# Reordering the hand-over from the last pair's attention to the mixture-of-experts feed-forward, with a new split of squaring across engines

A Trainium2 kernel in raw Bass, reviewed for correctness before it was run.

## The reference

~~~python
import numpy as np
import jax
import jax.numpy as jnp
def _softmax(x, axis=-1):
    return jax.nn.softmax(x, axis=axis)
def _gelu(x):
    return jax.nn.gelu(x, approximate=True)
def _silu(x):
    return jax.nn.silu(x)
def _sigmoid(x):
    return jax.nn.sigmoid(x)
def _layernorm(x, axis=-1, eps=1e-05):
    m = jnp.mean(x, axis=axis, keepdims=True)
    v = jnp.var(x, axis=axis, keepdims=True)
    return (x - m) / jnp.sqrt(v + eps)
def _scatter_add(tgt, idx, src, axis=0):
    return tgt.at[idx].add(src)
def _segment_sum(src, seg, n):
    return jax.ops.segment_sum(src, seg, n)
kernel_name = 'mk_decoder_preln_d1_seqx_r8_90b70a'
def setup_inputs(seed: int=0):
    np.random.seed(seed)
    _w = jnp.asarray
    def _rec_inputs():
        import jax
        import jax.numpy as jnp
        _rk = jax.random.key(seed)
        x = -0.0003929 + 0.9999 * jax.random.normal(jax.random.fold_in(_rk, 1), (8, 56, 128), jnp.float32)
        _lenS = 56 - jax.random.randint(jax.random.fold_in(_rk, 7), (8,), 0, max(1, 56 // 4) + 1, jnp.int32)
        _lenS2 = 1500 - jax.random.randint(jax.random.fold_in(_rk, 8), (8,), 0, max(1, 1500 // 4) + 1, jnp.int32)
        _ctx_1024P = jax.random.normal(jax.random.fold_in(_rk, 11), (8, 16, 128), jnp.float32)
        _ctx_1024c = jax.random.dirichlet(jax.random.fold_in(_rk, 511), 0.3 * jnp.ones((16,), jnp.float32), (8, 1500))
        _ctx_1024t = jnp.einsum('bsk,bkd->bsd', _ctx_1024c, _ctx_1024P)
        _ctx_1024t = _ctx_1024t * jax.lax.rsqrt(jnp.mean(jnp.square(_ctx_1024t)) + 1e-12) * 0.953939
        ctx_1024 = 2.81802e-05 + 1.00001 * (_ctx_1024t + 0.3 * jax.random.normal(jax.random.fold_in(_rk, 611), (8, 1500, 128), jnp.float32))
        return (x, ctx_1024)
    x, ctx_1024 = _rec_inputs()
    def _L0_attn_setup():
        import jax, jax.numpy as jnp
        import numpy as np
        N_EMBD = 128
        N_HEAD = 16
        HEAD_DIM = N_EMBD // N_HEAD
        KV_RANK = 32
        Q_RANK = 64
        ROPE_DIM = 32
        B, T = (2, 256)
        EPS = 1e-06
        def _rope_tables(T, dim):
            inv_freq = 1.0 / 10000.0 ** (np.arange(0, dim, 2, dtype=np.float32) / dim)
            t = np.arange(T, dtype=np.float32)
            freqs = np.outer(t, inv_freq)
            emb = np.concatenate([freqs, freqs], -1)
            return (jnp.asarray(np.cos(emb)), jnp.asarray(np.sin(emb)))
        def _apply_rope(x, cos, sin):
            d2 = x.shape[-1] // 2
            x1, x2 = (x[..., :d2], x[..., d2:])
            rot = jnp.concatenate([-x2, x1], axis=-1)
            return x * cos[None, None, :, :] + rot * sin[None, None, :, :]
        key = jax.random.key(seed)
        ks = jax.random.split(key, 10)
        def w(k, fan_in, fan_out):
            return jax.random.normal(k, (fan_in, fan_out), dtype=jnp.float32) * fan_in ** (-0.5)
        return {'x': jax.random.normal(ks[0], (B, T, N_EMBD), dtype=jnp.float32), 'W_kv': w(ks[1], N_EMBD, KV_RANK), 'g_kv': jnp.ones((KV_RANK,), dtype=jnp.float32), 'W_kdec': w(ks[2], KV_RANK, N_HEAD * HEAD_DIM), 'W_vdec': w(ks[3], KV_RANK, N_HEAD * HEAD_DIM), 'W_q': w(ks[4], N_EMBD, Q_RANK), 'W_qdec': w(ks[5], Q_RANK, N_HEAD * HEAD_DIM), 'W_krope': w(ks[6], N_EMBD, N_HEAD * ROPE_DIM), 'W_qrope': w(ks[7], Q_RANK, N_HEAD * ROPE_DIM), 'W_o': w(ks[8], N_HEAD * HEAD_DIM, N_EMBD)}
    _L0_attn_all = _L0_attn_setup()
    _L0_attn_in = {k: v for k, v in _L0_attn_all.items() if k in ('W_kv', 'g_kv', 'W_kdec', 'W_vdec', 'W_q', 'W_qdec', 'W_krope', 'W_qrope', 'W_o')}
    del _L0_attn_all
    def _L0_xattn_setup():
        import jax, jax.numpy as jnp
        import numpy as np
        import math
        B, L, D = (4, 512, 128)
        M = 32
        EPS = 1e-06
        key = jax.random.key(seed)
        kq, kk, kv, kp = jax.random.split(key, 4)
        Q = jax.random.normal(kq, (B, L, D), dtype=jnp.float32)
        K = jax.random.normal(kk, (B, L, D), dtype=jnp.float32)
        V = jax.random.normal(kv, (B, L, D), dtype=jnp.float32)
        projection = jax.random.normal(kp, (M, D), dtype=jnp.float32)
        return {'Q': Q, 'K': K, 'V': V, 'projection': projection}
    _L0_xattn_all = _L0_xattn_setup()
    _L0_xattn_in = {k: v for k, v in _L0_xattn_all.items() if k in ('projection',)}
    del _L0_xattn_all
    def _L0_ffn_setup():
        import jax, jax.numpy as jnp
        import numpy as np
        B, T, D, H, E, TOPK = (2, 256, 128, 512, 8, 2)
        def sq_relu(x):
            return jnp.square(jax.nn.relu(x))
        key = jax.random.key(seed)
        ks = jax.random.split(key, 6)
        s = 0.02
        return {'x': jax.random.normal(ks[0], (B, T, D), dtype=jnp.float32), 'W_router': jax.random.normal(ks[1], (D, E), dtype=jnp.float32) * s, 'W_up': jax.random.normal(ks[2], (E, D, H), dtype=jnp.float32) * s, 'W_down': jax.random.normal(ks[3], (E, H, D), dtype=jnp.float32) * s, 'W_sh_up': jax.random.normal(ks[4], (D, H), dtype=jnp.float32) * s, 'W_sh_down': jax.random.normal(ks[5], (H, D), dtype=jnp.float32) * s}
    _L0_ffn_all = _L0_ffn_setup()
    _L0_ffn_in = {k: v for k, v in _L0_ffn_all.items() if k in ('W_router', 'W_up', 'W_down', 'W_sh_up', 'W_sh_down')}
    del _L0_ffn_all
    return {'x': x, 'ctx_1024': ctx_1024, 'L0_attn_W_kv': _L0_attn_in['W_kv'], 'L0_attn_g_kv': _L0_attn_in['g_kv'], 'L0_attn_W_kdec': _L0_attn_in['W_kdec'], 'L0_attn_W_vdec': _L0_attn_in['W_vdec'], 'L0_attn_W_q': _L0_attn_in['W_q'], 'L0_attn_W_qdec': _L0_attn_in['W_qdec'], 'L0_attn_W_krope': _L0_attn_in['W_krope'], 'L0_attn_W_qrope': _L0_attn_in['W_qrope'], 'L0_attn_W_o': _L0_attn_in['W_o'], 'L0_xattn_projection': _L0_xattn_in['projection'], 'L0_ffn_W_router': _L0_ffn_in['W_router'], 'L0_ffn_W_up': _L0_ffn_in['W_up'], 'L0_ffn_W_down': _L0_ffn_in['W_down'], 'L0_ffn_W_sh_up': _L0_ffn_in['W_sh_up'], 'L0_ffn_W_sh_down': _L0_ffn_in['W_sh_down']}
def reference(x, ctx_1024, L0_attn_W_kv, L0_attn_g_kv, L0_attn_W_kdec, L0_attn_W_vdec, L0_attn_W_q, L0_attn_W_qdec, L0_attn_W_krope, L0_attn_W_qrope, L0_attn_W_o, L0_xattn_projection, L0_ffn_W_router, L0_ffn_W_up, L0_ffn_W_down, L0_ffn_W_sh_up, L0_ffn_W_sh_down):
    import jax
    import jax.numpy as jnp
    def _L0_attn_ref(x, W_kv, g_kv, W_kdec, W_vdec, W_q, W_qdec, W_krope, W_qrope, W_o):
        import jax, jax.numpy as jnp
        import numpy as np
        N_EMBD = 128
        N_HEAD = 16
        HEAD_DIM = N_EMBD // N_HEAD
        KV_RANK = 32
        Q_RANK = 64
        ROPE_DIM = 32
        B, T = (2, 256)
        EPS = 1e-06
        def _rope_tables(T, dim):
            inv_freq = 1.0 / 10000.0 ** (np.arange(0, dim, 2, dtype=np.float32) / dim)
            t = np.arange(T, dtype=np.float32)
            freqs = np.outer(t, inv_freq)
            emb = np.concatenate([freqs, freqs], -1)
            return (jnp.asarray(np.cos(emb)), jnp.asarray(np.sin(emb)))
        def _apply_rope(x, cos, sin):
            d2 = x.shape[-1] // 2
            x1, x2 = (x[..., :d2], x[..., d2:])
            rot = jnp.concatenate([-x2, x1], axis=-1)
            return x * cos[None, None, :, :] + rot * sin[None, None, :, :]
        Bx, Tx, C = x.shape
        kv_c = x @ W_kv
        kv_c = kv_c * jax.lax.rsqrt(jnp.mean(kv_c * kv_c, axis=-1, keepdims=True) + EPS) * g_kv
        q_c = x @ W_q
        def heads(y, d):
            return y.reshape(Bx, Tx, N_HEAD, d).transpose(0, 2, 1, 3)
        k_content = heads(kv_c @ W_kdec, HEAD_DIM)
        v = heads(kv_c @ W_vdec, HEAD_DIM)
        q_content = heads(q_c @ W_qdec, HEAD_DIM)
        k_rope = heads(x @ W_krope, ROPE_DIM)
        q_rope = heads(q_c @ W_qrope, ROPE_DIM)
        cos, sin = _rope_tables(Tx, ROPE_DIM)
        q_rope = _apply_rope(q_rope, cos, sin)
        k_rope = _apply_rope(k_rope, cos, sin)
        q = jnp.concatenate([q_content, q_rope], axis=-1)
        k = jnp.concatenate([k_content, k_rope], axis=-1)
        scale = 1.0 / jnp.sqrt(jnp.float32(q.shape[-1]))
        scores = jnp.einsum('bhqd,bhkd->bhqk', q, k) * scale
        causal = jnp.tril(jnp.ones((Tx, Tx), dtype=bool))
        scores = jnp.where(causal[None, None], scores, jnp.float32(-jnp.inf))
        attn = jax.nn.softmax(scores, axis=-1)
        out = jnp.einsum('bhqk,bhkd->bhqd', attn, v)
        out = out.transpose(0, 2, 1, 3).reshape(Bx, Tx, N_HEAD * HEAD_DIM)
        return out @ W_o
    def _L0_xattn_ref(Q, K, V, projection):
        import jax, jax.numpy as jnp
        import numpy as np
        import math
        B, L, D = (4, 512, 128)
        M = 32
        EPS = 1e-06
        d_model = Q.shape[-1]
        m = projection.shape[0]
        inv_sqrt_d = 1.0 / math.sqrt(d_model)
        rf_q = jnp.exp(jnp.einsum('bld,md->blm', Q * inv_sqrt_d, projection)) / math.sqrt(m)
        rf_k = jnp.exp(jnp.einsum('bld,md->blm', K * inv_sqrt_d, projection))
        KV = jnp.einsum('blm,bld->bmd', rf_k, V)
        Z = jnp.sum(rf_k, axis=1)
        out = jnp.einsum('blm,bmd->bld', rf_q, KV)
        normalizer = jnp.einsum('blm,bm->bl', rf_q, Z) + EPS
        return out / normalizer[..., None]
    def _L0_ffn_ref(x, W_router, W_up, W_down, W_sh_up, W_sh_down):
        import jax, jax.numpy as jnp
        import numpy as np
        B, T, D, H, E, TOPK = (2, 256, 128, 512, 8, 2)
        def sq_relu(x):
            return jnp.square(jax.nn.relu(x))
        Bb, Tt, Dd = x.shape
        x_flat = x.reshape(-1, Dd)
        N = x_flat.shape[0]
        logits = x_flat @ W_router
        probs = jax.nn.sigmoid(logits)
        topk_probs, topk_idx = jax.lax.top_k(probs, TOPK)
        topk_probs = topk_probs / (jnp.sum(topk_probs, axis=-1, keepdims=True) + 1e-06)
        combine = jnp.zeros((N, E), dtype=x.dtype).at[jnp.arange(N)[:, None], topk_idx].add(topk_probs)
        out = sq_relu(x_flat @ W_sh_up) @ W_sh_down
        for e in range(E):
            h = sq_relu(x_flat @ W_up[e])
            out = out + combine[:, e:e + 1] * (h @ W_down[e])
        return out.reshape(Bb, Tt, Dd)
    x = x + _L0_attn_ref(_layernorm(x, axis=-1), L0_attn_W_kv, L0_attn_g_kv, L0_attn_W_kdec, L0_attn_W_vdec, L0_attn_W_q, L0_attn_W_qdec, L0_attn_W_krope, L0_attn_W_qrope, L0_attn_W_o)
    x = x + _L0_xattn_ref(_layernorm(x, axis=-1), ctx_1024, ctx_1024, L0_xattn_projection)
    x = x + _L0_ffn_ref(_layernorm(x, axis=-1), L0_ffn_W_router, L0_ffn_W_up, L0_ffn_W_down, L0_ffn_W_sh_up, L0_ffn_W_sh_down)
    return x
_drawn_inputs = setup_inputs
def setup_inputs(seed=0):
    import zlib
    import numpy as np
    out = dict(_drawn_inputs(seed))
    spreads = {'L0_attn_g_kv': (1.0, 0.2)}
    factors = {'L0_ffn_W_router': 3.853,
     'L0_ffn_W_up': 3.716,
     'L0_ffn_W_down': 3.391,
     'L0_ffn_W_sh_up': 3.259,
     'L0_ffn_W_sh_down': 2.92}
    for name, (base, spread) in spreads.items():
        noise = np.random.default_rng([zlib.crc32(name.encode()), seed]).standard_normal(out[name].shape)
        drawn = base * np.exp(spread * noise) if base else spread * noise
        out[name] = jnp.asarray(drawn.astype(out[name].dtype))
    for name, factor in factors.items():
        out[name] = (out[name] * factor).astype(out[name].dtype)
    return out
~~~

## The kernel before

This version passed the check below.

Parts that the change does not touch are left out, as marked.

~~~python
from contextlib import ExitStack
import concourse.bass as bass
from concourse import mybir
import numpy as np
F32 = mybir.dt.float32
F32R = mybir.dt.float32r
U32 = mybir.dt.uint32
ALU = mybir.AluOpType
ACT = mybir.ActivationFunctionType
AX_X = mybir.AxisListType.X
B, T, D = 8, 56, 128
H, HD, RD = 16, 8, 32
KVR, QR = 32, 64
L, M = 1500, 32
E, HID = 8, 512
LN_EPS, RMS_EPS, XN_EPS, TOPK_EPS = 1e-5, 1e-6, 1e-6, 1e-6
SLOT = 64
PAIRS = B // 2
QK = HD + RD
HP = H // 2
VW = HD + 1
NT = B * T
GR = 4
CT = -(-L // 128)
GL = CT * 32
CW = D + 2
RING = 3
CHUNKS = HID // 128
NCH = (E + 1) * CHUNKS
PIECE = 6
NPC = NCH // PIECE
PPP = 2 * NPC // PAIRS
AHEAD = 3
NSP = NCH - CHUNKS
DONE = (B - 2) * T
LATE = 3
LATE_AT = (8, 13, 21)
SQUARED = (3, 4, 5, 6)
WARM = 2
WARM_YT = 1
WARM_RFQ, WARM_Y3 = 2, 2
NEG = -3.0e38
W128 = dict(xpad=PAIRS * 128, ident=128, wkv=KVR, wq=QR, proj=M, krope=H * RD, wo=D, router=E, mask=T, cos=RD, sin=RD, iota=E)
COL = {}
for _k, _n in W128.items():
    COL[_k] = (sum(v for v in list(W128.values())[:len(COL)]), _n)
N_X = W128["xpad"]
N_A = N_X + sum(W128[k] for k in ("ident", "wkv", "wq", "proj"))
N_W = sum(W128.values())
def decoder_layer(nc, pack128, wqcat, pack32, ctx_nat, ctx_tr, w_up, w_down, share, out):
    with ExitStack() as stack:
        def sb(name, shape, dt=F32):
            return stack.enter_context(nc.sbuf_tensor(name, shape, dt))
        def sem(name):
            return stack.enter_context(nc.semaphore(name))
# ... lines 56 to 63 left out
        wuh, wul = sb("wuh", [128, NCH, 128], F32R), sb("wul", [128, NCH, 128], F32R)
        wdh, wdl = sb("wdh", [128, NSP, 128], F32R), sb("wdl", [128, NSP, 128], F32R)
        wde = sb("wde", [128, CHUNKS, 128])
        stats = sb("stats", [128, 3, PAIRS, 6])
        mv = sb("mv", [128, 3, PAIRS, 2])
# ... lines 69 to 111 left out
        RA = stack.enter_context(nc.psum_tensor("RA", [128, 2, 512], F32))
        RB = stack.enter_context(nc.psum_tensor("RB", [128, 2, 512], F32))
        M0 = stack.enter_context(nc.psum_tensor("M0", [128, 512], F32))
        X0 = stack.enter_context(nc.psum_tensor("X0", [128, 512], F32))
        C0 = stack.enter_context(nc.psum_tensor("C0", [128, 512], F32))
        K0 = stack.enter_context(nc.psum_tensor("K0", [128, 512], F32))
# ... lines 118 to 123 left out
        accv = acc[:, :, 0:T]
        he = craw[:, (E + 4) * NT:(E + 4) * NT + CHUNKS * B * SLOT].rearrange("p (k b t) -> p k b t", k=CHUNKS, b=B)
        fin = y1
        rt0q = [a[:, :, :].rearrange("p q (g d) -> p (q g) d", g=4) for a in (x2, y3T)]
        kvt, kvsq, kvn = (x1[:, k, :].rearrange("p (q d) -> p q d", q=PAIRS) for k in range(3))
        ctxn = craw[:, RING * GR * GL:].rearrange("p (r d) -> p r d", r=RING)
        ctxtv = craw[:, 0:RING * GR * GL].rearrange("p (r g t) -> p r g t", r=RING, g=GR)
        ubank = [RA[:, 0, :], RA[:, 1, :], RB[:, 0, :], RB[:, 1, :], M0[:, :]]
        UB = len(ubank)
        obank = [C0[:, :], K0[:, :]]
        def on_pool(c):
            return c % 8 in (1, 3, 7) and c < NSP - 1
        def in_bank(c):
            return AHEAD <= c < NSP and not on_pool(c)
        def full(c, t):
            return ubank[c % UB][:, t] if in_bank(c) else hf[:, c % 4, t]
        def nth(c):
            return c + AHEAD
        def piece(n):
            return n if n < AHEAD else n - AHEAD
        def span(n):
            return slice(0, DONE) if n < AHEAD else slice(DONE, NT) if piece(n) < AHEAD else slice(0, NT)
        def low_count(n):
            return sum(on_pool(piece(k)) == on_pool(piece(n)) for k in range(n + 1))
        def wait_low(engine, n):
            engine.wait_ge(S["hlp"] if on_pool(piece(n)) else S["hlv"], low_count(n))
        def products(n):
            return n + 1 - sum(piece(k) in SQUARED for k in range(n + 1))
        def wait_full(engine, n):
            c = piece(n)
            if c in SQUARED:
                engine.wait_ge(S["sq"], SQUARED.index(c) + 1)
            else:
                engine.wait_ge(S["h"], products(n))
        def pieces(k):
            j = k % NPC
            return slice(j * PIECE, min((j + 1) * PIECE, NCH if k < NPC else NSP))
        def raw(k):
            at_k = pieces(k)
            return wraw[:, k % 2, 0:at_k.stop - at_k.start, :]
        def tiles(b):
            return ctxn[:, b % RING, :].rearrange("p (j d) -> p j d", j=CT)
        def col(name):
            a, n = COL[name]
# ... lines 168 to 175 left out
        s_w = [sem("s_w0"), sem("s_w1")]
        names = """pads ones qcT qcp qTv ln_stat ln_mean ln_eps ln_pow y1 yT qc kvtok kvcp kvsq kvss kvms kvpow kvn kvtp kvnT v vv
            pq kr pk rq rc rk qadd kadd qtp ktp qT kT sc idm smx sub prb ptp pT pv rsum atn atp atT wo x1 y2 y2tp y2T
            pj rfqp rfq xo den drec x2 y3 y3tp y3T y3l cs rf rft ck kvs wh wl lg en one prbs topv topx topf dsum drc selc cmb
            cmtp cT up rl h sq hh hlv hlp dn ot acc0 accp ftp base fin""".split()
        S = {n: sem("s_" + n) for n in names}
        block = stack.enter_context(nc.Block())
# ... lines 183 to 224 left out
        def _(pe):
            def slots(a, b):
                return a[:, b // 2, (b % 2) * SLOT:(b % 2) * SLOT + SLOT]
            def ctx_scores(b):
                pe.wait_ge(s_ct[b % RING], 16 * (b // RING + 1))
                if b >= 1:
# ... lines 231 to 234 left out
            def ctx_sums(b):
                pe.wait_ge(S["rft"], b + 1)
                pe.wait_ge(s_cn[b % RING], 16 * (b // RING + 1))
                if b >= 1:
                    pe.wait_ge(S["kvs"], b)
                for j in range(CT):
                    g = j % GR
                    mm = pe.matmul(K0[M * g:M * (g + 1), 0:D + 1], rft[:, b % 2, j, :], tiles(b)[:, j, 0:D + 1],
                                   start=(j < GR), stop=(j >= CT - GR))
                mm.then_inc(S["ck"], 1)
            def keep_warm(n, bank=K0):
                for _ in range(n):
                    pe.matmul(bank[:, 0:128], ident, ident, start=True, stop=True)
# ... lines 248 to 329 left out
            def heads_turned(p):
                pe.wait_ge(S["atn"], p + 1)
                pe.transpose(M0[:, 144:272], at[:, :, :].rearrange("p h d -> p (h d)"), ident).then_inc(S["atp"], 1)
            def attn_out(p):
                pe.wait_ge(S["atT"], p + 1)
                pe.matmul(M0[:, 272:400], atT[:, :], col("wo"), start=True, stop=True).then_inc(S["wo"], 1)
            def y2_transpose(p):
                pe.wait_ge(S["y2"], p + 1)
                if p >= 1:
                    pe.wait_ge(S["y3T"], 2 * p)
                pe.transpose(X0[:, 0:128], y2[:, :], ident).then_inc(S["y2tp"], 1)
            def query_features(p):
                pe.wait_ge(S["y2T"], p + 1)
                pe.wait_ge(S["pj"], 2)
                pe.matmul(X0[:, 128:256], proj4[:, :, :].rearrange("p g m -> p (g m)"), y2T[:, :], start=True, stop=True).then_inc(S["rfqp"], 1)
            def cross_out(p):
                pe.wait_ge(S["rfq"], p + 1)
                pe.wait_ge(S["kvs"], 2 * p + 2)
                for i in range(2):
                    mm = pe.matmul(X0[i * SLOT:(i + 1) * SLOT, 256:256 + D + 1], rfq[:, i * SLOT:(i + 1) * SLOT],
                                   kvs[:, 2 * p + i, :], start=True, stop=True)
                mm.then_inc(S["xo"], 1)
            def y3_transpose(p):
                pe.wait_ge(S["y3"], p + 1)
                pe.transpose(X0[:, 0:128], y3[:, :], ident).then_inc(S["y3tp"], 1)
            pe.wait_ge(S["pads"], 1)
            for _ in range(WARM):
# ... lines 357 to 415 left out
            probabilities_turned(0)
            ctx_scores(1)
            for p in range(1, PAIRS):
                more = p < PAIRS - 1
# ... lines 420 to 423 left out
                if more:
# ... lines 425 to 427 left out
                    if p >= 2:
                        y3_transpose(p - 2)
                    ctx_sums(2 * p - 1)
                    ctx_scores(2 * p)
                    masked_scores(p)
                    y2_transpose(p - 1)
                    ctx_sums(2 * p)
                    ctx_scores(2 * p + 1)
                    query_features(p - 1)
                    queries(p + 1)
                    probabilities_turned(p)
                    cross_out(p - 1)
                else:
                    ctx_sums(2 * p - 1)
                    attn_out(p - 1)
                    y3_transpose(p - 2)
                    masked_scores(p)
                    ctx_scores(2 * p)
                    y2_transpose(p - 1)
                    query_features(p - 1)
                    ctx_scores(2 * p + 1)
                    probabilities_turned(p)
                    cross_out(p - 1)
                    ctx_sums(2 * p)
            attend(PAIRS - 1)
            y3_transpose(PAIRS - 2)
            ctx_sums(B - 1)
            heads_turned(PAIRS - 1)
            attn_out(PAIRS - 1)
            def product_high(bank, wh, wl, xh, first):
                pe.matmul(bank, wh, xh, start=first, stop=False)
                pe.matmul(bank, wl, xh, start=False, stop=False)
            def product_low(bank, wh, xl, last):
                return pe.matmul(bank, wh, xl, start=False, stop=last)
            def tokens(a, b0, b1):
                return a.rearrange("p q (i t) -> p (q i) t", i=2)[:, b0:b1, 0:T]
            def up_high(c, b0, b1):
                if c % PIECE == 0:
                    pe.wait_ge(S["wl"], c // PIECE + 1)
                product_high(ubank[c % UB][:, b0 * T:b1 * T], wuh[:, c, :], wul[:, c, :], tokens(y3h[:, :, :], b0, b1), True)
            def up_low(c, b0, b1):
                return product_low(ubank[c % UB][:, b0 * T:b1 * T], wuh[:, c, :], tokens(y3l[:, :, :], b0, b1), True)
            def up(c):
                if c >= UB:
                    if in_bank(c - UB):
                        wait_low(pe, nth(c - UB))
                    elif c - UB in SQUARED:
                        pe.wait_ge(S["rl"], nth(c - UB) + 1)
                    else:
                        pe.wait_ge(S["h"], products(nth(c - UB)))
                up_high(c, 0, B)
                up_low(c, 0, B).then_inc(S["up"], 1)
            def router(p):
                return pe.matmul(M0[:, p * E:(p + 1) * E], y3T[:, p, :], col("router"), start=True, stop=True)
            def down(n):
                c, t = piece(n), span(n)
                e, j = divmod(c, CHUNKS)
                if j == 0 and e >= 2:
                    pe.wait_ge(S["acc0"], 1) if e == 2 else pe.wait_ge(S["ot"], e - 2)
                if c % PIECE == 0:
                    pe.wait_ge(S["wl"], NPC + c // PIECE + 1)
                pe.wait_ge(S["hh"], n + 1)
                bank = obank[e % 2][:, t]
                last = j == CHUNKS - 1
                product_high(bank, wdh[:, c, :], wdl[:, c, :], hh[:, c % 4, t], j == 0 and n != nth(0))
                wait_low(pe, n)
                mm = product_low(bank, wdh[:, c, :], hl[:, c % 4, t], last)
                if n >= AHEAD:
                    mm.then_inc(S["dn"], 1)
            p, done = PAIRS - 1, B - 2
            for c in range(4):
                up_high(c, 0, done)
            pe.wait_ge(S["y3l"], p)
            for c in range(4):
                mm = up_low(c, 0, done)
                if c < AHEAD:
                    mm.then_inc(S["up"], 1)
            y2_transpose(p)
            for q in range(p):
                router(q)
            query_features(p)
            pe.wait_ge(S["kvs"], B)
            keep_warm(WARM_RFQ)
            cross_out(p)
            for n in range(AHEAD - 1):
                down(n)
            keep_warm(WARM_Y3)
            y3_transpose(p)
            down(AHEAD - 1)
            pe.wait_ge(S["y3T"], 2 * PAIRS)
            router(p).then_inc(S["lg"], 1)
            for c in range(4):
                up_high(c, done, B)
                if c == 0:
                    pe.wait_ge(S["y3l"], PAIRS)
                up_low(c, done, B).then_inc(S["up"], 1)
            pe.wait_ge(S["en"], 1)
            up(UB - 1)
            def down_last(c):
                k = c - NSP
                if k == 0:
                    pe.wait_ge(S["ot"], E - 2)
                    pe.wait_ge(s_wde, 16)
                pe.wait_ge(S["h"], products(nth(c)))
                for p in range(PAIRS):
                    mm = pe.matmul(obank[E % 2][:, p * 128:(p + 1) * 128],
                                   he[:, k, 2 * p:2 * p + 2, :].rearrange("p b t -> p (b t)"), wde[:, k, :],
                                   start=(k == 0 and p == 0), stop=(k == CHUNKS - 1 and p == PAIRS - 1))
                mm.then_inc(S["dn"], 1)
            def sums_turned():
                pe.wait_ge(S["accp"], E - 1)
                for p in range(PAIRS):
                    mm = pe.transpose(X0[:, p * 128:(p + 1) * 128], acc[:, 2 * p:2 * p + 2, :].rearrange("p b t -> p (b t)"), ident)
                mm.then_inc(S["ftp"], 1)
            for c in range(NCH):
                if c == NCH - 1:
                    sums_turned()
                down(nth(c)) if c < NSP else down_last(c)
                if c + UB < NCH:
                    up(c + UB)
                if c == 3:
                    pe.wait_ge(S["cmb"], 1)
                    for p in range(PAIRS):
                        mm = pe.transpose(X0[0:E, p * 128:(p + 1) * 128], sel[:, 4, p, :], ident)
                    mm.then_inc(S["cmtp"], 1)
        @block.scalar
        def _(act):
            def copy(dst, src, after, n, done, scale=1.0):
                act.wait_ge(S[after], n)
                act.activation(dst, src, ACT.Copy, scale=scale).then_inc(S[done], 1)
            def flat(a):
                return a.rearrange("p a b -> p (a b)")
            def ctx_exp(b):
                act.wait_ge(S["cs"], b + 1)
                if b >= 1:
# ... lines 563 to 567 left out
            def weights_high(k):
                act.wait_ge(s_w[k % 2], 16 * (k // 2 + 1))
                act.activation((wuh if k < NPC else wdh)[:, pieces(k), :], raw(k), ACT.Copy).then_inc(S["wh"], 1)
            def y3_copies(p):
                copy(y3T[:, p, :], X0[:, 0:128], "y3tp", p + 1, "y3T")
                copy(y3h[:, p, :], X0[:, 0:128], "y3tp", p + 1, "y3T")
            def query_exp(p):
                act.wait_ge(S["rfqp"], p + 1)
                if p >= 1:
                    act.wait_ge(S["xo"], p)
                act.activation(rfq[:, :], X0[:, 128:256], ACT.Exp, scale=float(D) ** -0.5).then_inc(S["rfq"], 1)
            copy(yT[:, 0, :], M0[:, 0:128], "yT", 1, "qc")
            copy(qcT[:, 0, :], X0[:, 0:128], "qcp", 1, "qcT")
# ... lines 581 to 583 left out
            def turned_queries(p):
                copy(flat(qT[:, :, :]), flat(RA[:, :, :]), "qtp", p + 1, "qT")
            def half(dst, g, after, p, done):
                copy(flat(dst[:, g * HP // 2:(g + 1) * HP // 2, :]), RB[:, g, :], after, 2 * p + g + 1, done)
            def probabilities(p, o):
# ... lines 589 to 599 left out
            ctx_exp(0)
            copy(flat(kvnT[:, 1:PAIRS, :]), X0[0:KVR, 128:512], "kvtp", 2, "kvnT", scale=p32[:, 256:257])
            probabilities(0, 1)
            weights_high(0)
            act.wait_ge(S["v"], 1)
            act.wait_ge(S["ones"], 1)
            for o in range(2):
                src = M0[64 * o:64 * o + 64, :].rearrange("p (b j d) -> p b j d", b=B, j=HP)
                ins = act.activation(vv[64 * o:64 * o + 64, :, :, o * VW:o * VW + HD], src, ACT.Copy)
            ins.then_inc(S["vv"], 1)
            half(pT, 0, "ptp", 0, "pT")
            half(pT, 1, "ptp", 0, "pT")
            ctx_kv(0)
            ctx_exp(1)
            weights_high(1)
            for p in range(1, PAIRS):
                act.wait_ge(S["sc"], 2 * p)
                half(kT, 0, "ktp", p, "kT")
                half(kT, 1, "ktp", p, "kT")
                copy(atT[:, :], M0[:, 144:272], "atp", p, "atT")
                turned_queries(p)
                if p == 2:
                    y3_copies(p - 2)
                ctx_kv(2 * p - 1)
                if p < PAIRS - 1:
                    ctx_exp(2 * p)
                    weights_high(3 * p - 1)
                    weights_high(3 * p)
                    probabilities(p, 0)
                    copy(y2T[:, :], X0[:, 0:128], "y2tp", p, "y2T")
                    ctx_kv(2 * p)
                    ctx_exp(2 * p + 1)
                    probabilities(p, 1)
                    query_exp(p - 1)
                else:
                    y3_copies(p - 2)
                    ctx_exp(2 * p)
                    probabilities(p, 0)
                    copy(y2T[:, :], X0[:, 0:128], "y2tp", p, "y2T")
                    probabilities(p, 1)
                    query_exp(p - 1)
                    ctx_exp(2 * p + 1)
                act.wait_ge(S["pv"], p)
                half(pT, 0, "ptp", p, "pT")
                half(pT, 1, "ptp", p, "pT")
                if p == PAIRS - 1:
                    ctx_kv(2 * p)
                weights_high(3 * p + 1 if p < PAIRS - 1 else 3 * p - 1)
            def relu(n):
                c, t = piece(n), span(n)
                act.wait_ge(S["up"], n + 1)
                if n >= 2:
                    wait_full(act, n - 2)
                act.activation(rl[n % 2][:, t], ubank[c % UB][:, t], ACT.Relu).then_inc(S["rl"], 1)
            def square(n):
                c, t = piece(n), span(n)
                act.wait_ge(S["rl"], n + 1)
                if c >= 4 and not in_bank(c):
                    wait_low(act, nth(c - 4))
                act.activation(full(c, t), rl[n % 2][:, t], ACT.Square).then_inc(S["sq"], 1)
            def hidden_high(n):
                c, t = piece(n), span(n)
                wait_full(act, n)
                if c >= 4:
                    act.wait_ge(S["dn"], c - 3)
                act.activation(hh[:, c % 4, t], full(c, t), ACT.Copy).then_inc(S["hh"], 1)
            p = PAIRS - 1
            y3_copies(p - 1)
            copy(atT[:, :], M0[:, 144:272], "atp", p + 1, "atT")
            ctx_kv(B - 1)
            relu(0)
            relu(1)
            copy(y2T[:, :], X0[:, 0:128], "y2tp", p + 1, "y2T")
            hidden_high(0)
            query_exp(p)
            for n in range(2, AHEAD):
                relu(n)
                hidden_high(n - 1)
            hidden_high(AHEAD - 1)
            y3_copies(p)
            relu(nth(0))
            act.wait_ge(S["lg"], 1)
            act.activation(gate[:, 0, :, :], M0[:, 0:PAIRS * E].rearrange("p (q e) -> p q e", q=PAIRS), ACT.Exp,
                           scale=-1.0).then_inc(S["en"], 1)
            for c in range(1, NCH):
                relu(nth(c))
                if c - 1 < NSP:
                    hidden_high(nth(c - 1))
                if c in SQUARED:
                    square(nth(c))
                if c in LATE_AT:
                    weights_high(2 * NPC - LATE + LATE_AT.index(c))
                if c == 7:
                    copy(flat(cT[:, :, :]), X0[0:E, :], "cmtp", 1, "cT")
            act.wait_ge(S["fin"], PAIRS)
            act.dma_start(out[:, 2:4, :], fin[:, 2:4, :]).then_inc(s_out, 16)
        @block.gpsimd
        def _(pool):
            pool.memset(mhalf[:, :], -0.5)
            pool.memset(vv[:, :, :, :], 0.0).then_inc(S["pads"], 1)
            pool.memset(qtok[:, :, QK:SLOT], 0.0)
            pool.memset(ktok[:, :, QK:SLOT], 0.0)
            pool.memset(pr[:, :, :, T:SLOT], 0.0).then_inc(S["pads"], 1)
            def power(dst, src, after, n, done):
                pool.wait_ge(S[after], n)
                pool.tensor_tensor(dst, src, mhalf[:, 0:src.shape[1]], ALU.pow).then_inc(S[done], 1)
            pool.wait_ge(S["pads"], 2)
            power(rstd[:, 0, 0:1], vpe[:, 0, 0:1], "ln_eps", 1, "ln_pow")
            pool.wait_ge(s_inA, 16)
            pool.tensor_copy(wq2[:, :, :], col("wq").unsqueeze(1).broadcast_to([128, 2, QR])).then_inc(S["pj"], 1)
            power(rstd[:, 0, 1:PAIRS], vpe[:, 0, 1:PAIRS], "ln_eps", 2, "ln_pow")
            def normalise(p):
                pool.tensor_scalar(y1[:, p, :], xin[:, p, :], mv[:, 0, p, 0:1], rstd[:, 0, p:p + 1],
                                   ALU.subtract, ALU.mult).then_inc(S["y1"], 1)
            pool.wait_ge(S["ln_pow"], 2)
            pool.wait_ge(S["y1"], 1)
            normalise(1)
            power(kvrs[:, 0:1], kvms[:, 0:1], "kvms", 1, "kvpow")
            normalise(2)
            normalise(3)
            pool.tensor_copy(proj4[:, :, :], col("proj").unsqueeze(1).broadcast_to([128, GR, M])).then_inc(S["pj"], 1)
            def key_sums(p):
                if p == 0:
                    pool.wait_ge(S["rk"], 2)
                else:
                    pool.wait_ge(S["rk"], 3 * p + 2)
                    pool.wait_ge(S["ktp"], 2 * p)
                for g in range(2):
                    heads_g = slice(g * H // 2, (g + 1) * H // 2)
                    pool.tensor_tensor(ktok[:, heads_g, HD:QK], rt[0][:, heads_g, :], rt[1][:, heads_g, :],
                                       ALU.add).then_inc(S["kadd"], 1)
            key_sums(0)
            power(kvrs[:, 1:PAIRS], kvms[:, 1:PAIRS], "kvms", 2, "kvpow")
            key_sums(1)
            def low(dst, src, high, done):
                pool.tensor_tensor(dst, src, high.bitcast(F32), ALU.subtract).then_inc(S[done], 1)
            def weights_low(k):
                pool.wait_ge(S["wh"], k + 1)
                h, l = (wuh, wul) if k < NPC else (wdh, wdl)
                low(l[:, pieces(k), :], raw(k), h[:, pieces(k), :], "wl")
            def ln_power(k, p):
                power(rstd[:, k, p:p + 1], vpe[:, k, p:p + 1], "ln_eps", 2 * p + k + 2, "ln_pow")
            weights_low(0)
            for p in range(1, PAIRS):
                weights_low(3 * p - 2)
                if p >= 2:
                    ln_power(2, p - 2)
                ln_power(1, p - 1)
                if p < PAIRS - 1:
                    key_sums(p + 1)
                if p < PAIRS - 1:
                    weights_low(3 * p - 1)
                    weights_low(3 * p)
            ln_power(2, PAIRS - 2)
            weights_low(3 * PAIRS - 4)
            def hidden_low(n):
                c, t = piece(n), span(n)
                if not on_pool(c):
                    return
                pool.wait_ge(S["hh"], n + 1)
                if c >= 4:
                    pool.wait_ge(S["dn"], c - 3)
                low(hl[:, c % 4, t], hf[:, c % 4, t], hh[:, c % 4, t], "hlp")
            ln_power(1, PAIRS - 1)
            for n in range(AHEAD):
                hidden_low(n)
            ln_power(2, PAIRS - 1)
            def add_expert(e):
                pool.wait_ge(S["ot"], e)
                if e == 1:
                    pool.wait_ge(S["acc0"], 1)
                else:
                    pool.wait_ge(S["accp"], e - 1)
                pool.tensor_tensor(accv, accv, ot[:, e % 2, :].rearrange("p (b t) -> p b t", b=B),
                                   ALU.add).then_inc(S["accp"], 1)
            for c in range(NCH):
                if c < NSP:
                    hidden_low(nth(c))
                if c % CHUNKS == CHUNKS - 1 and c >= 3 * CHUNKS - 1:
                    add_expert(c // CHUNKS - 1)
                if c in LATE_AT:
                    weights_low(2 * NPC - LATE + LATE_AT.index(c))
        @block.vector
        def _(v):
            count = {}
            def step(ins, name):
                ins.then_inc(S[name], 1)
                count[name] = count.get(name, 0) + 1
            def own(name):
                v.wait_ge(S[name], count[name])
            def bcast(a, shape):
                return a.unsqueeze(len(a.shape)).broadcast_to(shape)
            def high(dst, src):
                return v.tensor_copy(dst, src)
            def low(dst, src, h):
                return v.tensor_tensor(dst, src, h.bitcast(F32), ALU.subtract)
            def features_turned(b):
# ... lines 797 to 799 left out
                step(v.transpose(rft[:, b % 2, :, :].rearrange("p j m -> p (j m)"), rf[:, :]), "rft")
            def y3_low(p):
                v.wait_ge(S["y3T"], 2 * p + 2)
                step(low(y3l[:, p, :], y3T[:, p, :], y3h[:, p, :]), "y3l")
            def ln_stats(x, k, p):
                step(v.bn_stats(stats[:, k, p, :], x), "ln_stat")
            def ln_mean(k, p):
                own("ln_stat")
                step(v.bn_aggr(mv[:, k, p, :], stats[:, k, p, :]), "ln_mean")
            def ln_eps(k, p0, p1):
                own("ln_mean")
                step(v.tensor_scalar(vpe[:, k, p0:p1], mv[:, k, p0:p1, 1], LN_EPS, None, ALU.add), "ln_eps")
            def ln_apply(dst, x, k, p):
                return v.tensor_scalar(dst, x, mv[:, k, p, 0:1], rstd[:, k, p:p + 1], ALU.subtract, ALU.mult)
# ... lines 814 to 849 left out
            def times_cos(region, bufs=rt):
                v.tensor_tensor(by_bank(bufs[0]), heads(region)[:, :, :, HD:QK], table("cos", 0, RD, c4), ALU.mult)
            def times_sin(region, k, done, bufs=rt):
                a, b = (0, 16) if k == 0 else (16, 0)
                step(v.tensor_tensor(by_bank(bufs[1])[:, :, :, a:a + 16], heads(region)[:, :, :, HD + b:HD + b + 16],
                                     table("sin", a, a + 16, half), ALU.mult), done)
            def content(region, tok, done):
                th = tok[:, :, :].rearrange("p (g h) d -> p g h d", g=2)
                step(v.tensor_copy(th[:, :, :, 0:HD], heads(region)[:, :, :, 0:HD]), done)
# ... lines 859 to 869 left out
            def attn_norm(p):
                own("rsum")
                if p >= 1:
                    v.wait_ge(S["atp"], p)
                step(v.tensor_tensor(at[:, :, :], M0[:, 0:HP * 2 * VW].rearrange("p (h d) -> p h d", h=H)[:, :, 0:HD],
                                     bcast(rs[:, :], [128, H, HD]), ALU.mult), "atn")
# ... lines 876 to 881 left out
            def norm2(p):
                v.wait_ge(S["ln_pow"], 2 * p + 3)
                if p >= 1:
                    v.wait_ge(S["y2tp"], p)
                step(ln_apply(y2[:, :], x1[:, p, :], 1, p), "y2")
            def cross_sums(p):
                v.wait_ge(S["xo"], p + 1)
                step(v.tensor_scalar(den[:, 0:1], X0[:, 256 + D:257 + D], XN_EPS * float(M) ** 0.5, None, ALU.add), "den")
            def cross_recip():
                own("den")
                step(v.reciprocal(den[:, 1:2], den[:, 0:1]), "drec")
            def residual2(p):
                own("drec")
                step(v.scalar_tensor_tensor(out=x2[:, p, :], in0=X0[:, 256:256 + D], scalar=den[:, 1:2], in1=x1[:, p, :],
                                            op0=ALU.mult, op1=ALU.add), "x2")
            def stats2(p):
                own("x2")
                ln_stats(x2[:, p, :], 2, p)
            def norm3(p):
                v.wait_ge(S["ln_pow"], 2 * p + 4)
                if p >= 1:
# ... lines 903 to 908 left out
            def query_reads(bufs=rt):
                times_sin(RA, 0, "rq", bufs)
                times_sin(RA, 1, "rq", bufs)
                query_cos()
            def cross_residual(p):
                cross_sums(p)
                cross_recip()
# ... lines 916 to 961 left out
            for p in range(1, PAIRS):
# ... lines 963 to 966 left out
                if p >= 2:
                    cross_residual(p - 2)
                    norm3(p - 2)
                if more:
                    own("qadd")
# ... lines 972 to 975 left out
                if more:
                    times_sin(RB, 0, "rk")
                ln_mean(1, p - 1)
                ln_eps(1, p - 1, p)
                if more:
                    times_sin(RB, 1, "rk")
# ... lines 982 to 994 left out
                    content(RA, qtok, "rq")
                    query_sum()
                else:
                    features_turned(2 * p)
                    features_turned(2 * p + 1)
                    cross_residual(p - 1)
                if p >= 2:
                    y3_low(p - 2)
            def tok(a):
                return a.rearrange("p (b t) -> p b t", b=B)
            def hidden(n):
                c, t = piece(n), span(n)
                if c in SQUARED:
                    return
                v.wait_ge(S["rl"], n + 1)
                if c >= NSP:
                    step(v.scalar_tensor_tensor(out=he[:, c - NSP, :, 0:T], in0=tok(ubank[c % UB][:, t]), scalar=0.0,
                                                in1=tok(rl[n % 2][:, t]), op0=ALU.max, op1=ALU.mult), "h")
                    return
                if c >= 4 and not in_bank(c):
                    v.wait_ge(S["hh"], nth(c - 4) + 1)
                    wait_low(v, nth(c - 4))
                step(v.scalar_tensor_tensor(out=full(c, t), in0=ubank[c % UB][:, t], scalar=0.0, in1=rl[n % 2][:, t],
                                            op0=ALU.max, op1=ALU.mult), "h")
            def hidden_low(n):
                c, t = piece(n), span(n)
                if on_pool(c):
                    return
                v.wait_ge(S["hh"], n + 1)
                if c >= 4:
                    v.wait_ge(S["dn"], c - 3)
                step(low(hl[:, c % 4, t], full(c, t), hh[:, c % 4, t]), "hlv")
            p = PAIRS - 1
            norm3(p - 1)
            attn_sums(p)
            attn_norm(p)
            residual1(p)
            stats1(p)
            ln_mean(1, p)
            ln_eps(1, p, p + 1)
            y3_low(p - 1)
            norm2(p)
            hidden(0)
            hidden(1)
            hidden_low(0)
            cross_sums(p)
            cross_recip()
            residual2(p)
            stats2(p)
            ln_mean(2, p)
            ln_eps(2, p, p + 1)
            for n in range(2, AHEAD):
                hidden(n)
            norm3(p)
            for n in range(2, AHEAD):
                hidden_low(n)
            y3_low(p)
            def expert_out(e):
                v.wait_ge(S["dn"], CHUNKS * (e + 1))
                if e == 0:
                    step(v.tensor_copy(accv, tok(obank[0][:, 0:NT])), "acc0")
                    return
                v.wait_ge(s_cb[e > 2], 16 * (2 if e <= 2 else E - 3))
                if e >= 3:
                    v.wait_ge(S["accp"], e - 2)
                step(v.tensor_tensor(ot[:, e % 2, :], obank[e % 2][:, 0:NT], cb[:, e - 1, :], ALU.mult), "ot")
            shape = [128, PAIRS, E]
            def choose_probs():
                v.memset(acc[:, :, T:SLOT], 0.0)
# ... lines 1064 to 1113 left out
def _constants():
# ... lines 1115 to 1121 left out
    return {
        "ident": np.eye(128, dtype=np.float32), "mask": mask.reshape(128, T), "cos": cos.reshape(128, RD),
        "sin": sin.reshape(128, RD), "iota": np.tile(np.arange(E, dtype=np.float32), (128, 1)),
    }
def kernel(x, ctx_1024, L0_attn_W_kv, L0_attn_g_kv, L0_attn_W_kdec, L0_attn_W_vdec, L0_attn_W_q, L0_attn_W_qdec,
# ... lines 1127 to 1154 left out
    args = [nc.dram_tensor(k, v.shape, mybir.dt.from_np(v.dtype), kind="ExternalInput").ap() for k, v in arrays.items()]
    out = nc.dram_tensor("out", (128, PAIRS, D), F32, kind="ExternalOutput").ap()
    share = nc.dram_tensor("share", (E, B, T), F32, kind="Internal").ap()
# ... lines 1158 to 1161 left out
~~~

## The change

The change shortens the tail in which the last pair of sequences leaves attention and cross-attention while the feed-forward of the first six sequences has already begun. The critical chain of the last pair (head transpose, output projection, second norm, random features, cross output, third norm) is issued ahead of work that can wait, and up and down products fill the gaps on the tensor engine. `SQUARED` is now indexed by work item instead of by chunk, so the scalar engine also squares the first parts of chunks 0 and 1. One low-weight piece moves later on the Pool engine through `LOW_AT`, and the last `y3l` is computed straight from PSUM.

~~~diff
--- before.py
+++ after.py
@@ -34,12 +34,13 @@
 NSP = NCH - CHUNKS
 DONE = (B - 2) * T
 LATE = 3
 LATE_AT = (8, 13, 21)
-SQUARED = (3, 4, 5, 6)
+LOW_AT = (5, 8, 13, 21)
+SQUARED = (0, 1, 6, 7, 8, 9)
 WARM = 2
 WARM_YT = 1
-WARM_RFQ, WARM_Y3 = 2, 2
+WARM_Y3 = 2
 NEG = -3.0e38
 W128 = dict(xpad=PAIRS * 128, ident=128, wkv=KVR, wq=QR, proj=M, krope=H * RD, wo=D, router=E, mask=T, cos=RD, sin=RD, iota=E)
 COL = {}
 for _k, _n in W128.items():
@@ -147,13 +148,12 @@
             return sum(on_pool(piece(k)) == on_pool(piece(n)) for k in range(n + 1))
         def wait_low(engine, n):
             engine.wait_ge(S["hlp"] if on_pool(piece(n)) else S["hlv"], low_count(n))
         def products(n):
-            return n + 1 - sum(piece(k) in SQUARED for k in range(n + 1))
+            return n + 1 - sum(k in SQUARED for k in range(n + 1))
         def wait_full(engine, n):
-            c = piece(n)
-            if c in SQUARED:
-                engine.wait_ge(S["sq"], SQUARED.index(c) + 1)
+            if n in SQUARED:
+                engine.wait_ge(S["sq"], SQUARED.index(n) + 1)
             else:
                 engine.wait_ge(S["h"], products(n))
         def pieces(k):
             j = k % NPC
@@ -443,17 +443,17 @@
                     y3_transpose(p - 2)
                     masked_scores(p)
                     ctx_scores(2 * p)
                     y2_transpose(p - 1)
+                    ctx_scores(2 * p + 1)
                     query_features(p - 1)
-                    ctx_scores(2 * p + 1)
                     probabilities_turned(p)
                     cross_out(p - 1)
                     ctx_sums(2 * p)
             attend(PAIRS - 1)
-            y3_transpose(PAIRS - 2)
             ctx_sums(B - 1)
             heads_turned(PAIRS - 1)
+            y3_transpose(PAIRS - 2)
             attn_out(PAIRS - 1)
             def product_high(bank, wh, wl, xh, first):
                 pe.matmul(bank, wh, xh, start=first, stop=False)
                 pe.matmul(bank, wl, xh, start=False, stop=False)
@@ -470,58 +470,63 @@
             def up(c):
                 if c >= UB:
                     if in_bank(c - UB):
                         wait_low(pe, nth(c - UB))
-                    elif c - UB in SQUARED:
+                    elif nth(c - UB) in SQUARED:
                         pe.wait_ge(S["rl"], nth(c - UB) + 1)
                     else:
                         pe.wait_ge(S["h"], products(nth(c - UB)))
                 up_high(c, 0, B)
                 up_low(c, 0, B).then_inc(S["up"], 1)
             def router(p):
                 return pe.matmul(M0[:, p * E:(p + 1) * E], y3T[:, p, :], col("router"), start=True, stop=True)
-            def down(n):
+            def down_high(n):
                 c, t = piece(n), span(n)
                 e, j = divmod(c, CHUNKS)
                 if j == 0 and e >= 2:
                     pe.wait_ge(S["acc0"], 1) if e == 2 else pe.wait_ge(S["ot"], e - 2)
                 if c % PIECE == 0:
                     pe.wait_ge(S["wl"], NPC + c // PIECE + 1)
                 pe.wait_ge(S["hh"], n + 1)
-                bank = obank[e % 2][:, t]
-                last = j == CHUNKS - 1
-                product_high(bank, wdh[:, c, :], wdl[:, c, :], hh[:, c % 4, t], j == 0 and n != nth(0))
+                product_high(obank[e % 2][:, t], wdh[:, c, :], wdl[:, c, :], hh[:, c % 4, t], j == 0 and n != nth(0))
+            def down_low(n):
+                c, t = piece(n), span(n)
+                e, j = divmod(c, CHUNKS)
                 wait_low(pe, n)
-                mm = product_low(bank, wdh[:, c, :], hl[:, c % 4, t], last)
+                mm = product_low(obank[e % 2][:, t], wdh[:, c, :], hl[:, c % 4, t], j == CHUNKS - 1)
                 if n >= AHEAD:
                     mm.then_inc(S["dn"], 1)
+            def down(n):
+                down_high(n)
+                down_low(n)
             p, done = PAIRS - 1, B - 2
-            for c in range(4):
+            for c in range(3):
                 up_high(c, 0, done)
+            y2_transpose(p)
+            up_high(3, 0, done)
+            query_features(p)
             pe.wait_ge(S["y3l"], p)
-            for c in range(4):
-                mm = up_low(c, 0, done)
-                if c < AHEAD:
-                    mm.then_inc(S["up"], 1)
-            y2_transpose(p)
+            for c in range(2):
+                up_low(c, 0, done).then_inc(S["up"], 1)
+            pe.wait_ge(S["kvs"], B)
+            cross_out(p)
+            up_low(2, 0, done).then_inc(S["up"], 1)
+            up_low(3, 0, done)
             for q in range(p):
                 router(q)
-            query_features(p)
-            pe.wait_ge(S["kvs"], B)
-            keep_warm(WARM_RFQ)
-            cross_out(p)
-            for n in range(AHEAD - 1):
-                down(n)
+            down_high(0)
             keep_warm(WARM_Y3)
             y3_transpose(p)
-            down(AHEAD - 1)
             pe.wait_ge(S["y3T"], 2 * PAIRS)
             router(p).then_inc(S["lg"], 1)
             for c in range(4):
                 up_high(c, done, B)
                 if c == 0:
                     pe.wait_ge(S["y3l"], PAIRS)
                 up_low(c, done, B).then_inc(S["up"], 1)
+            down_low(0)
+            for n in range(1, AHEAD):
+                down(n)
             pe.wait_ge(S["en"], 1)
             up(UB - 1)
             def down_last(c):
                 k = c - NSP
@@ -636,10 +641,10 @@
                     ctx_exp(2 * p)
                     probabilities(p, 0)
                     copy(y2T[:, :], X0[:, 0:128], "y2tp", p, "y2T")
                     probabilities(p, 1)
+                    ctx_exp(2 * p + 1)
                     query_exp(p - 1)
-                    ctx_exp(2 * p + 1)
                 act.wait_ge(S["pv"], p)
                 half(pT, 0, "ptp", p, "pT")
                 half(pT, 1, "ptp", p, "pT")
                 if p == PAIRS - 1:
@@ -663,30 +668,31 @@
                 if c >= 4:
                     act.wait_ge(S["dn"], c - 3)
                 act.activation(hh[:, c % 4, t], full(c, t), ACT.Copy).then_inc(S["hh"], 1)
             p = PAIRS - 1
+            copy(atT[:, :], M0[:, 144:272], "atp", p + 1, "atT")
             y3_copies(p - 1)
-            copy(atT[:, :], M0[:, 144:272], "atp", p + 1, "atT")
             ctx_kv(B - 1)
+            copy(y2T[:, :], X0[:, 0:128], "y2tp", p + 1, "y2T")
+            query_exp(p)
             relu(0)
+            square(0)
+            hidden_high(0)
             relu(1)
-            copy(y2T[:, :], X0[:, 0:128], "y2tp", p + 1, "y2T")
-            hidden_high(0)
-            query_exp(p)
-            for n in range(2, AHEAD):
-                relu(n)
-                hidden_high(n - 1)
-            hidden_high(AHEAD - 1)
+            square(1)
+            relu(2)
             y3_copies(p)
+            hidden_high(1)
+            hidden_high(2)
             relu(nth(0))
             act.wait_ge(S["lg"], 1)
             act.activation(gate[:, 0, :, :], M0[:, 0:PAIRS * E].rearrange("p (q e) -> p q e", q=PAIRS), ACT.Exp,
                            scale=-1.0).then_inc(S["en"], 1)
             for c in range(1, NCH):
                 relu(nth(c))
                 if c - 1 < NSP:
                     hidden_high(nth(c - 1))
-                if c in SQUARED:
+                if nth(c) in SQUARED:
                     square(nth(c))
                 if c in LATE_AT:
                     weights_high(2 * NPC - LATE + LATE_AT.index(c))
                 if c == 7:
@@ -750,9 +756,8 @@
                 if p < PAIRS - 1:
                     weights_low(3 * p - 1)
                     weights_low(3 * p)
             ln_power(2, PAIRS - 2)
-            weights_low(3 * PAIRS - 4)
             def hidden_low(n):
                 c, t = piece(n), span(n)
                 if not on_pool(c):
                     return
@@ -760,11 +765,12 @@
                 if c >= 4:
                     pool.wait_ge(S["dn"], c - 3)
                 low(hl[:, c % 4, t], hf[:, c % 4, t], hh[:, c % 4, t], "hlp")
             ln_power(1, PAIRS - 1)
+            ln_power(2, PAIRS - 1)
+            pool.wait_ge(S["y3"], PAIRS)
             for n in range(AHEAD):
                 hidden_low(n)
-            ln_power(2, PAIRS - 1)
             def add_expert(e):
                 pool.wait_ge(S["ot"], e)
                 if e == 1:
                     pool.wait_ge(S["acc0"], 1)
@@ -776,10 +782,10 @@
                 if c < NSP:
                     hidden_low(nth(c))
                 if c % CHUNKS == CHUNKS - 1 and c >= 3 * CHUNKS - 1:
                     add_expert(c // CHUNKS - 1)
-                if c in LATE_AT:
-                    weights_low(2 * NPC - LATE + LATE_AT.index(c))
+                if c in LOW_AT:
+                    weights_low(2 * NPC - len(LOW_AT) + LOW_AT.index(c))
         @block.vector
         def _(v):
             count = {}
             def step(ins, name):
@@ -1003,9 +1009,9 @@
             def tok(a):
                 return a.rearrange("p (b t) -> p b t", b=B)
             def hidden(n):
                 c, t = piece(n), span(n)
-                if c in SQUARED:
+                if n in SQUARED:
                     return
                 v.wait_ge(S["rl"], n + 1)
                 if c >= NSP:
                     step(v.scalar_tensor_tensor(out=he[:, c - NSP, :, 0:T], in0=tok(ubank[c % UB][:, t]), scalar=0.0,
@@ -1024,32 +1030,24 @@
                 if c >= 4:
                     v.wait_ge(S["dn"], c - 3)
                 step(low(hl[:, c % 4, t], full(c, t), hh[:, c % 4, t]), "hlv")
             p = PAIRS - 1
-            norm3(p - 1)
             attn_sums(p)
             attn_norm(p)
+            norm3(p - 1)
             residual1(p)
             stats1(p)
             ln_mean(1, p)
             ln_eps(1, p, p + 1)
             y3_low(p - 1)
             norm2(p)
-            hidden(0)
-            hidden(1)
+            cross_residual(p)
+            norm3(p)
+            hidden(2)
             hidden_low(0)
-            cross_sums(p)
-            cross_recip()
-            residual2(p)
-            stats2(p)
-            ln_mean(2, p)
-            ln_eps(2, p, p + 1)
-            for n in range(2, AHEAD):
-                hidden(n)
-            norm3(p)
-            for n in range(2, AHEAD):
-                hidden_low(n)
-            y3_low(p)
+            v.wait_ge(S["y3T"], 2 * PAIRS)
+            step(low(y3l[:, p, :], X0[:, 0:128], y3h[:, p, :]), "y3l")
+            hidden_low(2)
             def expert_out(e):
                 v.wait_ge(S["dn"], CHUNKS * (e + 1))
                 if e == 0:
                     step(v.tensor_copy(accv, tok(obank[0][:, 0:NT])), "acc0")
~~~

## The check

The check is the build for the chip, then a run in the instruction-level simulator with its race detector on. The run must end, and the outputs must be finite and agree with the reference within bounds. The ways it can end:

A. it passes
B. a data race: two accesses to the same memory (SBUF, PSUM or DRAM) that nothing orders, a PSUM bank conflict among them
C. a semaphore race: a wait that different increments can meet, or an increment or clear that is not ordered with a wait and can change what the wait sees
D. deadlock or hang: instructions wait on each other for ever, whether the build finds the cycle, the simulator stops, or the run times out
E. NaN or inf turns up in an output or on the way
F. wrong values: finite, but they differ from the reference by more than the check allows
G. a read of memory that was never written or still holds another tile's data, or an access out of bounds
H. the build refuses the kernel: no space, an operand or instruction that the hardware rules do not allow, or a check of the builder such as low-precision accumulation
I. the chip stops the program with an error

## The review, before the run

**Least trusted place: `y3h[:, 2, :]`, written by the scalar engine and read by the first up products.**

`up_high(c, 0, done)` with `done = 6` streams `tokens(y3h, 0, 6)`. That covers pairs 0, 1 and 2. Pair 2 is written by `y3_copies(PAIRS - 2)` on the scalar engine. The only wait in `up_high` is on `wl`, and `wl >= 1` was met long before.

- **Old order.** The scalar engine ran `y3_copies(p - 1)` and then `copy(atT...)`. On the tensor engine `attn_out(3)` waits `atT >= 4`. That wait therefore also covered the y3h write, although nothing names it.
- **New order.** The scalar engine runs `copy(atT...)` and then `y3_copies(p - 1)`. The tensor engine runs `heads_turned(3)`, `y3_transpose(2)`, `attn_out(3)`, `up_high(0..2)`. `atT >= 4` now says nothing about y3h.
- **Next covering wait.** The first waits that do cover it, `y3T >= 2 * p = 6` among them, are inside `y2_transpose(3)`, which comes after `up_high(0)`, `(1)` and `(2)`. `wait_ge(S["y3l"], p)` is later still.

The overlap is real, not only formal. After `atT` reaches 4 the tensor engine has one 128-column matmul before `up_high(0)`. In that time the scalar engine must finish two copies from X0, y3T and then y3h, each with a fixed latency. The read would probably meet pair 2 of y3h before its first write. The unordered write and read are the root.

**Checked and found safe**
- `SQUARED` by n: `sq` counts 1..6 for n = 0, 1, 6, 7, 8, 9. `products` gives h = 1 at n=2, 2, 3, 4 at n=3..5, and 5 at n=10. Vector skips the same n, and `up(8)` uses `rl >= 7`.
- `square` for n=7..9 has c = 4..6, all in bank; c = 3 skips the reuse wait because c < 4.
- `up` counts: three first parts, four second parts, then `up(4)` makes 8 = nth(4)+1.
- RA0/RA1/RB0 second parts: `hh >= 1` covers `relu(0)`. `y3T >= 8` follows `relu(1)` and `relu(2)`. `y3l >= 4` follows vector's `hidden(2)` before RB0 is rewritten.
- C0: `down_high(0)` starts the bank after `kvs >= 8`. n=3 uses start=False on columns 336:448, whose bits that start cleared, so it overwrites. Splitting high and low keeps the accumulation intact.
- K0: `keep_warm` writes after `kvs >= 8` and before expert 1 starts.
- M0: routers follow `y2_transpose(3)`, whose `y2 >= 4` follows `residual1`'s read. `up(4)` waits `en`.
- X0: the moved `y3_transpose(2)` waits `y3 >= 3`, after `cross_residual(2)`. The direct `y3l` read follows `y3T >= 8`, and the `cmtp` transposes wait on the later `cmb`.
- `weights_low(8)` at c=5 keeps order 8..11; `down(nth(12))` needs `wl >= 9`, which depends on nothing past c=5. The staging reload sits in unseen code, but the `wl` order is unchanged.
- `ln_pow` reaches 10 before `norm3(3)`. Pool's `y3 >= 4` wait comes after both powers.
- Deadlock: `ctx_scores(7)` before `query_features(2)` matches `ctx_exp(7)` before `query_exp(2)`. `ctx_exp(7)` needs `features_turned(6)`, and no visible line makes that depend on `query_exp(2)`. In the tail, `y2_transpose(3)`, `query_features(3)`, `cross_out(3)`, `y3_transpose(3)` each wait on work already issued elsewhere.
- Numerics: relu then Square equals the max-multiply form.

Chances: A 5%, B 79%, C 1%, D 3%, E 6%, F 2%, G 3%, H 1%, I 0%.

Forecast: B

## The result

The version failed with a data race.

~~~text
RaceCondition: Single-core race (core 0)
READ(y3h) without proper synchronization with prior op WRITE(y3h) which is Activation instruction #76, but this READ is only synchronized with Activation instructions through #74.
Prior Instruction I-1349 : ACT Activation wait:S[s_y3tp]>=3 out=[dt.float32r@y3h_set+256:[[512, 128], [1, 128]]] in=[dt.float32@X0_set:[[512, 128], [1, 128]], 0, 1, 0] func=ActivationFunctionType.Copy  update:S[s_y3T]++1
Current Instruction I-773 :  PE Matmult wait:S[s_wl]>=1 out=[dt.float32@RA_set:[[1024, 128], [1, 336]]] in=[dt.float32r@y3h_set:[[512, 128], [64, 6], [1, 56]], dt.float32r@wuh_set:[[4608, 128], [1, 128]]] start_tensor_calc=True stop_tensor_calc=False tile_size=(128, 128) tile_position=(0, 0) 
~~~

## The repair

A later version passed the same check. Against the failing version:

~~~diff
--- before.py
+++ after.py
@@ -493,18 +493,19 @@
                 e, j = divmod(c, CHUNKS)
                 wait_low(pe, n)
                 mm = product_low(obank[e % 2][:, t], wdh[:, c, :], hl[:, c % 4, t], j == CHUNKS - 1)
                 if n >= AHEAD:
                     mm.then_inc(S["dn"], 1)
             def down(n):
                 down_high(n)
                 down_low(n)
             p, done = PAIRS - 1, B - 2
+            pe.wait_ge(S["y3T"], 2 * p)
             for c in range(3):
                 up_high(c, 0, done)
             y2_transpose(p)
             up_high(3, 0, done)
             query_features(p)
             pe.wait_ge(S["y3l"], p)
             for c in range(2):
                 up_low(c, 0, done).then_inc(S["up"], 1)
             pe.wait_ge(S["kvs"], B)
~~~

## Why

**The fault.** Two engines conflict over `y3h[:, 2, :]`, and the change removed the only order between the write and the first three up products.

- The writer is the scalar engine. In `y3_copies(p - 1)` with `p = 3`, the line `copy(y3h[:, p, :], X0[:, 0:128], "y3tp", p + 1, "y3T")` runs for pair 2. It waits `y3tp >= 3` and writes at element 2 × 128 = 256.
- The reader is the tensor engine. `up_high(0, 0, done)` with `done = 6` streams `tokens(y3h[:, :, :], b0, b1)` over sequences 0 to 5, which are pairs 0, 1 and 2. Its only wait is `S["wl"] >= 1`, which concerns weights.

The message matches. The write is to `y3h_set+256` with `s_y3tp>=3`. The read is the `s_wl>=1` matmul over `[64, 6], [1, 56]`, giving 336 columns in `RA_set`. Only chunk 0 carries that wait with six sequences, so the read is the first matmul of `up_high(0, 0, done)`.

**How the order was lost.** Before the change the scalar engine ran `y3_copies(p - 1)` and then the `atT` copy. The tensor engine ran `y3_transpose(PAIRS - 2)`, `heads_turned`, `attn_out(PAIRS - 1)`, then the up products. `attn_out` waits `atT >= 4`, and the copy that gives the fourth increment came after both y3 copies on the same engine. So a wait written for another buffer also ordered `y3h`.

After the change the scalar engine runs the `atT` copy first. `atT >= 4` then proves nothing about the two copies behind it. The message says the read is synchronized through Activation #74 while the write is #76. That fits `atT` as #74, `y3T` as #75 and `y3h` as #76; the numbering itself is inferred from code order.

The next covering waits are inside `y2_transpose(3)`: `y2 >= 4`, because vector's `norm2(3)` follows `y3_low(2)` and its own wait on `y3T`, and then `y3T >= 2 * p = 6`. They stand after `up_high(0)`, `up_high(1)` and `up_high(2)`. Of the four first-part calls only `up_high(3)` is behind them. Pairs 0 and 1 were already safe: `y2_transpose(2)` in the loop had waited `y3T >= 4`. The message names one conflict; the other two calls are read from the code, not reported.

**The repair.** It is the single line `pe.wait_ge(S["y3T"], 2 * p)` before `for c in range(3):`. Each `y3_copies` raises `y3T` twice, first for `y3T` and then for `y3h`, so after pairs 0 to 2 the count is 6. Reaching 6 means the write named in the message has completed. This is a true data wait on the writer's own increment, so it cures the race and does not merely quiet the checker. It covers all three unguarded calls.

The wait adds no cycle. The `heads_turned(3)` and `y3_transpose(2)` that feed those scalar copies are issued earlier on the tensor engine. The version passed with nothing else altered, so the new `SQUARED` indexing, `LOW_AT`, the split of `down`, the moved Pool waits and the direct `y3l` read from X0 were not at fault.

Putting `y3_copies(p - 1)` back ahead of the `atT` copy should also restore the order, but only by the old accident (not run).

**Not settled.** The run does not show which bytes the matmul would have read on a chip.

## On a chip

It would be a real hazard on a chip: the Trainium skill's "Trainium Architecture — The Big Picture" says that engines run in parallel, are ordered only by semaphores, and that unsynchronised access to the same memory is a real hazard. The first up products for sequences 4 and 5 could take old bytes of `y3h` and give wrong hidden values without an error. Whether the timing would actually expose it is not shown.

## The review in hindsight

The review named the fault, the buffer, both engines and the letter. The deciding step was to ask what ordered `y3h` before the change when `up_high` waits only on `wl`. It answered that "That wait therefore also covered the y3h write, although nothing names it", and then saw that swapping two scalar lines empties the `atT >= 4` wait of that meaning. It also located the next covering wait inside `y2_transpose(3)`, after the first three up products; the repair adds the same `y3T` wait ahead of them.

Two statements go further than the run: "The overlap is real, not only formal" and "The read would probably meet pair 2 of y3h before its first write." The message shows a missing order, not which access would come first on a chip. The forecast did not depend on them.

## What to carry to other kernels

When two instructions on one engine change places, list every wait elsewhere on the semaphore of the one that moved forward, and ask which other buffers that wait was covering by program order alone. A consumer whose only wait names another buffer and does not cover the data it reads, like `up_high` waiting on `wl`, owes its safety to an earlier wait, so find that wait and check it again after each reordering. A covering wait that stands later in the consumer's own code protects nothing issued before it; put a wait on the producer's own semaphore ahead of the first read.
